# Edge-gated graph layer with GRU update, batch norm and residual

A Trainium2 kernel in raw Bass, and a series of changes to it. Each change is traced through the code, then its result is given.

The kernel first walks the nodes in chunks of 512: rows of `x` are normalised, transposed and passed through Relu into `hbuf`, and the tensor engine turns them into rows of `node_table` in HBM and into `dst_score`. The same loop turns edge ids into the columns `src_cols` and `dst_cols` and zeroes `agg`. The edges are then taken in turns of 16 tiles of 128: Pool gathers table rows by `idx_ring`, the scalar engine makes sigmoid gates, the vector engine makes masks, the tensor engine sums into a ring of four PSUM slots, and the vector engine adds each sum to a 128-column window of `agg`. GRU blocks are worked off inside these turns behind a count of complete blocks; batch norm, transposition back and the residual follow. Each engine runs its own instruction stream, and counted semaphores order every hand-over and every reuse of a buffer.

## The inputs

The reference program's inputs, by name, type and shape:

~~~text
x: float32 [12500, 128]
src: int32 [400000]
dst: int32 [400000]
L0_gnn_W_msg: float32 [128, 128]
L0_gnn_b_msg: float32 [128]
L0_gnn_W_att: float32 [256, 1]
L0_gnn_b_att: float32 [1]
L0_gnn_W_ih: float32 [384, 128]
L0_gnn_b_ih: float32 [384]
L0_gnn_W_hh: float32 [384, 128]
L0_gnn_b_hh: float32 [384]
L0_gnn_gamma: float32 [128]
L0_gnn_beta: float32 [128]
~~~

## The kernel

This version passes the check below. Parts that the changes do not touch are left out, as marked.

~~~python
from contextlib import ExitStack
import concourse.bass as bass
from concourse import mybir
F32 = mybir.dt.float32
I32 = mybir.dt.int32
U32 = mybir.dt.uint32
ALU = mybir.AluOpType
ACT = mybir.ActivationFunctionType
AX_X = mybir.AxisListType.X
ENGINE = mybir.EngineType
P = 128
SLOTS = 16
RING = 4
LAG = 2
CHUNK = 512
TPC = CHUNK // P
PER_TURN = 4
EPS = 1e-5
BOUNDED = "node ids and counts of blocks: 0 to the number of nodes by their definition"
def up(n, m):
    return -(-n // m) * m
def tiles_of(width):
    return [(j, min(P, width - j * P)) for j in range(-(-width // P))]
def earlier(turn, j, k):
    return (j - k, turn + 1) if j >= k else (j - k + SLOTS, turn)
def uses(turn, b, ring):
    return turn * (PER_TURN // ring) + b // ring
def back(turn, b, k):
    return (turn, b - k) if b >= k else (turn - 1, b - k + PER_TURN)
def wait_reuse(engine, semaphore, times):
    if not (isinstance(times, int) and times == 0):
        engine.wait_ge(semaphore, times)
def gnn_program(nc, x, src, dst, W_msg, b_msg, W_att, b_att, W_ih, b_ih, W_hh, b_hh, gamma, beta, out):
    NODES, D = x.shape
    EDGES = src.shape[0]
    assert D == P and EDGES % P == 0
    TILES = EDGES // P
    ROWS = next(r for r in range(P, 0, -1) if TILES % r == 0)
    COLS = TILES // ROWS
    STEPS = up(TILES, SLOTS)
    TURNS = STEPS // SLOTS
    EXTRA = up((NODES - 1) // P, SLOTS)
    EXTRA_TURNS = EXTRA // SLOTS
    assert EXTRA <= P and 0 < TILES % SLOTS
    ROW = D + 1
    REC = SLOTS + 4
    READY = SLOTS
    PAD = NODES + P
    CHUNKS = -(-NODES // CHUNK)
    LAST = NODES - (CHUNKS - 1) * CHUNK
    FULL_TURNS = (CHUNKS - 1) // PER_TURN
    assert (CHUNKS - 1) % PER_TURN == 0 and FULL_TURNS > 2
    assert COLS == CHUNKS
    BLOCKS = -(-NODES // P)
    X_PARTS = CHUNKS // 5
    LAST_BLOCK = NODES - (BLOCKS - 1) * P
    table = nc.dram_tensor("node_table", (NODES, ROW), F32, kind="Internal").ap()
    hT_dram = nc.dram_tensor("hT_spill", (P, NODES), F32, kind="Internal").ap()
    ex_starts_dram = nc.dram_tensor("extra_starts", (EXTRA, 1), I32, kind="Internal").ap()
    def width_of(c):
        return LAST if isinstance(c, int) and c == CHUNKS - 1 else CHUNK
    with ExitStack() as ctx:
        def sb(name, shape, dt=F32):
            return ctx.enter_context(nc.sbuf_tensor(name, shape, dt))
        def sem(name):
            return ctx.enter_context(nc.semaphore(name))
        def sems(name, n):
            return [sem(f"{name}{i}") for i in range(n)]
# ... lines 69 to 130 left out
        ps = ctx.enter_context(nc.psum_tensor("ps", [P, 8, 512], F32))
        def ps_rows(b, j):
            return ps[:, 2 + 2 * b + j // 2, (j % 2) * 256:(j % 2) * 256 + ROW]
        def ps_slot(j):
            return ps[:, j % RING, 0:P]
        R_SUM, Z_SUM, I_N, H_N = (slice(g * P, (g + 1) * P) for g in range(4))
# ... lines 137 to 160 left out
        rows_summed = sems("rows_summed", 2)
        score_summed = sem("score_summed")
        rows_done = sems("rows_done", 2)
        score_done = sem("score_done")
        table_stored = sems("table_stored", 2)
        h_stored = sems("h_stored", 2)
        edges_made = sems("edges_made", 2)
        edges_turned = sem("edges_turned")
        edges_kept = sem("edges_kept")
        idx_first = sem("idx_first")
        idx_ready = sems("idx_ready", SLOTS // RING)
        gathered = sems("gathered", SLOTS)
        mask_ready = sems("mask_ready", SLOTS)
        summed = sems("summed", SLOTS)
        gates_ready = sem("gates_ready")
        steps_added = sem("steps_added")
        prefix_made = sem("prefix_made")
        prefix_summed = sem("prefix_summed")
        ex_counted = sem("ex_counted")
# ... lines 180 to 206 left out
        o_stored = sems("o_stored", 4)
        def record(turn, engine):
            _, values = nc.values_load_multi_w_load_instructions(
                records[0:1, bass.ds(turn, 1), 0:SLOTS + 1].rearrange("o t r -> o (t r)"), engines=[engine],
                min_val=0, max_val=NODES, skip_runtime_bounds_check_because=BOUNDED)
            return values
        def any_extra(eng, engine):
            _, (total,) = nc.values_load_multi_w_load_instructions(
                more_all[0:1, 0:1], engines=[engine], min_val=0, max_val=EXTRA,
                skip_runtime_bounds_check_because=BOUNDED)
            register = eng.alloc_register(f"extra_steps_{engine.name}")
            eng.reg_mov(register, total)
            return eng.If_ne(register, 0)
        block = ctx.enter_context(nc.Block())
        @block.sync
        def _(sp):
            def load_x(turn, b):
                c = PER_TURN * turn + b
                wait_reuse(sp, z_first_done[b], turn)
                wait_reuse(sp, z_rest_done[b], turn)
                if width_of(c) == CHUNK:
                    sp.dma_start(xbuf[:, b, :, :], x[bass.ds(c * CHUNK, CHUNK), :].rearrange("(t p) d -> p t d", p=P)
                                 ).then_inc(x_loaded[b], 16)
                else:
                    for j, n in tiles_of(LAST):
                        sp.dma_start(xbuf[0:n, b, j, :], x[c * CHUNK + j * P:c * CHUNK + j * P + n, :]
                                     ).then_inc(x_loaded[b], 16)
            def load_edges(turn, b):
                c = PER_TURN * turn + b
                done = uses(turn, b, 2) - 1
                wait_reuse(sp, edges_made[b % 2], max(done, 0) if isinstance(turn, int) else done)
                for i, edges in enumerate((src, dst)):
                    sp.dma_start(edge_int[:, b, i, :], edges.rearrange("(p c e) -> p c e", c=COLS, e=P)[
                        :, bass.ds(c, 1), :].rearrange("p o e -> p (o e)")).then_inc(edges_loaded[b], 16)
            def store_h(turn, b):
                c = PER_TURN * turn + b
                sp.wait_ge(h_done[b % 2], uses(turn, b, 2) + 1)
                sp.dma_start(hT_dram[:, bass.ds(c * CHUNK, width_of(c))], hbuf[:, b % 2, 0:width_of(c)]
                             ).then_inc(h_stored[b % 2], 16)
            def store_rows(turn, b):
                c = PER_TURN * turn + b
                sp.wait_ge(rows_done[b % 2], uses(turn, b, 2) + 1)
                if width_of(c) == CHUNK:
                    sp.dma_start(table[bass.ds(c * CHUNK, CHUNK), :].rearrange("(t p) d -> p t d", p=P),
                                 rows_out[:, b % 2, :, :]).then_inc(table_stored[b % 2], 16)
                else:
                    for j, n in tiles_of(LAST):
                        sp.dma_start(table[c * CHUNK + j * P:c * CHUNK + j * P + n, :],
                                     rows_out[0:n, b % 2, j, :]).then_inc(table_stored[b % 2], 16)
            def iteration(turn, b):
                c = PER_TURN * turn + b
                known = isinstance(turn, int)
                if not known or c + 2 < CHUNKS:
                    load_edges(*((turn, b + 2) if b + 2 < PER_TURN else (turn + 1, b + 2 - PER_TURN)))
                if not known or c + 3 < CHUNKS:
                    load_x(*((turn, b + 3) if b + 3 < PER_TURN else (turn + 1, b + 3 - PER_TURN)))
                if not known or 0 <= c - 2 < CHUNKS:
                    store_h(*back(turn, b, 2))
                if not known or 0 <= c - 3 < CHUNKS:
                    store_rows(*back(turn, b, 3))
# ... lines 267 to 282 left out
            rest = dst[whole * SLOTS * P:EDGES].rearrange("(o j e) -> o j e", o=1, e=P)
            sp.wait_ge(consts_made, 10)
            with nc.allow_non_contiguous_dma(reason="one destination per tile of edges"):
                sp.dma_start(first_i[:, :], by_row[:, :, 0]).then_inc(firsts_loaded, 16)
# ... lines 287 to 313 left out
            with sp.Fori(0, BLOCKS - 1) as c:
                sp.wait_ge(block_free, c + 1)
                sp.dma_start(h_blk[:, :], hT_dram[:, bass.ds(c * P, P)]).then_inc(h_loaded, 16)
            sp.wait_ge(block_free, BLOCKS)
            sp.dma_start(h_blk[:, 0:LAST_BLOCK], hT_dram[:, NODES - LAST_BLOCK:NODES]).then_inc(h_loaded, 16)
            def store_out(turn, b):
                c = PER_TURN * turn + b
                sp.wait_ge(o_done[b], turn + 1)
                if width_of(c) == CHUNK:
                    sp.dma_start(out[bass.ds(c * CHUNK, CHUNK), :].rearrange("(t p) d -> p t d", p=P),
                                 xbuf[:, b, :, :]).then_inc(o_stored[b], 16)
                else:
                    for j, n in tiles_of(LAST):
                        sp.dma_start(out[c * CHUNK + j * P:c * CHUNK + j * P + n, :], xbuf[0:n, b, j, :]
                                     ).then_inc(o_stored[b], 16)
# ... lines 329 to 331 left out
            store_out(FULL_TURNS, 0)
            sp.wait_ge(o_stored[0], 16 * (FULL_TURNS + len(tiles_of(LAST))))
            for b in range(1, PER_TURN):
                sp.wait_ge(o_stored[b], 16 * FULL_TURNS)
        @block.gpsimd
        def _(pool):
            nc.gpsimd.memset(eps[:, :], EPS).then_inc(consts_made, 1)
            nc.gpsimd.memset(b_table[:, D:ROW], 0.0).then_inc(consts_made, 1)
            nc.gpsimd.memset(ones[:, :], 1.0).then_inc(consts_made, 1)
            nc.gpsimd.iota(lane[:, :], [[1, P]], base=0, channel_multiplier=0,
                           allow_small_or_imprecise_dtypes=True).then_inc(consts_made, 1)
            nc.gpsimd.iota(lane_p[:, :], [[0, 1]], base=0, channel_multiplier=1,
                           allow_small_or_imprecise_dtypes=True).then_inc(consts_made, 1)
            pool.wait_ge(consts_made, 5)
            nc.gpsimd.affine_select(out=ident[:, :], in_=ones[:, :], compare_op=ALU.is_equal, fill=0.0, base=0,
                                    pattern=[[1, P]], channel_multiplier=-1).then_inc(consts_made, 1)
            nc.gpsimd.affine_select(out=before[:, :], in_=ones[:, :], compare_op=ALU.is_gt, fill=0.0, base=0,
                                    pattern=[[1, P]], channel_multiplier=-1).then_inc(consts_made, 1)
            nc.gpsimd.memset(src_cols[:, TILES:], 0.0).then_inc(consts_made, 1)
            nc.gpsimd.memset(dst_cols[:, TILES:], -1.0).then_inc(consts_made, 1)
            nc.gpsimd.memset(records[:, TURNS - 1:, :], NODES).then_inc(consts_made, 1)
            def iteration(turn, b):
                c = PER_TURN * turn + b
                known = isinstance(turn, int)
                if not known or c < CHUNKS:
                    pool.wait_ge(edges_loaded[b], 32 * (turn + 1))
                    wait_reuse(pool, edges_turned, max(c - 1, 0) if known else c - 1)
                    pool.sem_inc(waits_passed, 1)
                    nc.gpsimd.tensor_copy(edge_f[:, b % 2, 0, :], edge_int[:, b, 0, :])
                    nc.gpsimd.tensor_scalar(edge_f[:, b % 2, 1, :], edge_int[:, b, 1, :], edge_int[:, b, 1, 0:1], None,
                                            ALU.subtract).then_inc(edges_made[b % 2], 1)
                if not known or 0 <= c - 1 < CHUNKS:
                    t1, b1 = back(turn, b, 1)
                    r1, n = b1 % 2, tiles_of(width_of(c - 1))[0][1]
                    pool.wait_ge(rstd_done[r1], uses(t1, b1, 2) + 1)
                    wait_reuse(pool, z_turned[r1], uses(t1, b1, 2))
                    pool.sem_inc(waits_passed, 1)
                    nc.gpsimd.tensor_scalar(zbuf[0:n, r1, 0, :], xbuf[0:n, b1, 0, :], mv[0:n, r1, 0, 0:1],
                                            rstd[0:n, r1, 0:1], ALU.subtract, ALU.mult).then_inc(z_first_done[b1], 1)
            for b in range(PER_TURN):
                iteration(0, b)
            with pool.Fori(1, FULL_TURNS) as turn:
                for b in range(PER_TURN):
                    iteration(turn, b)
            for b in range(2):
                iteration(FULL_TURNS, b)
            last_stores = 16 * (CHUNKS // 2 + len(tiles_of(LAST)))
            def gather(j):
                nc.gpsimd.indirect_dma_start(
                    row_ring[:, j, :], None, table,
                    bass.IndirectOffsetOnAxis(ap=idx_ring[:, j:j + 1], axis=0)).then_inc(gathered[j], 16)
            def steps(turn):
                for j in range(SLOTS):
                    pool.wait_ge(table_stored[0], last_stores)
                    pool.wait_ge(idx_ready[j // RING], turn)
                    pool.wait_ge(summed[j], turn)
                    gather(j)
            pool.wait_ge(table_stored[0], last_stores)
            pool.wait_ge(table_stored[1], 16 * (CHUNKS // 2))
            for j in range(SLOTS):
                pool.wait_ge(idx_first, 1)
                gather(j)
            with pool.Fori(1, TURNS) as turn:
                steps(turn)
            pool.wait_ge(more_totalled, 2)
            with any_extra(pool, ENGINE.Pool):
                pool.wait_ge(ex_idx_made, 1)
                for i, edges in enumerate((src, dst)):
                    nc.gpsimd.indirect_dma_start(
                        ex_int[0:EXTRA, i, :], None, edges.rearrange("(t e) -> t e", e=P),
                        bass.IndirectOffsetOnAxis(ap=ex_idx[0:EXTRA, :], axis=0)).then_inc(ex_gathered, 16)
                pool.wait_ge(ex_idx_first, 1)
                with pool.Fori(TURNS, TURNS + EXTRA_TURNS) as turn:
                    steps(turn)
        @block.scalar
        def _(act):
            def iteration(turn, b):
                c = PER_TURN * turn + b
                known = isinstance(turn, int)
                r = b % 2
                if not known or 0 <= c - 2 < CHUNKS:
                    w = width_of(c - 2)
                    act.wait_ge(z_turned[r], uses(turn, b, 2))
                    if not known or c >= 4:
                        act.wait_ge(h_stored[r], 16 * (uses(turn, b, 2) - 1))
                        act.wait_ge(rows_summed[r], uses(turn, b, 2) - 1)
                    nc.scalar.activation(hbuf[:, r, 0:w], ps[:, r, 0:w], ACT.Relu).then_inc(h_done[r], 1)
                if not known or 0 <= c - 3 < CHUNKS:
                    d, w = c - 3, width_of(c - 3)
                    act.wait_ge(score_summed, d + 1)
                    nc.scalar.activation(dst_score[:, bass.ds(d * CHUNK, w)], ps[:, 6, 0:w], ACT.Identity,
                                         bias=b_att_all[:, 0:1]).then_inc(score_done, 1)
                if not known or 0 <= c - 2 < CHUNKS:
                    d = c - 2
                    act.wait_ge(edges_turned, d + 1)
                    for i, cols in enumerate((src_cols, dst_cols)):
                        last = nc.scalar.copy(cols[:, 0:TILES].rearrange("e (p c) -> e c p", c=COLS)[:, bass.ds(d, 1), :],
                                              ps[:, 7, i * P:i * P + ROWS].unsqueeze(1))
                    last.then_inc(edges_kept, 1)
                if not known or c < CHUNKS:
                    n = len(tiles_of(width_of(c)))
                    act.wait_ge(mv_done[r], uses(turn, b, 2) + 1)
                    if not known or c >= 2:
                        act.wait_ge(rstd_done[r], uses(turn, b, 2))
                    nc.scalar.activation(std[:, r, 0:n], mv[:, r, 0:n, 1], ACT.Sqrt, bias=eps[:, 0:1]
                                         ).then_inc(std_done[r], 1)
                    if width_of(c) == CHUNK:
                        nc.scalar.mul(agg[:, bass.ds(c * CHUNK, CHUNK)].rearrange("p (t d) -> p t d", d=P),
                                      ones[:, :].unsqueeze(1).broadcast_to((P, TPC, P)), 0.0).then_inc(agg_zeroed, 1)
                    else:
                        for a in range(c * CHUNK, PAD, P):
                            last = nc.scalar.mul(agg[:, a:min(a + P, PAD)], ones[:, 0:min(P, PAD - a)], 0.0)
                        last.then_inc(agg_zeroed, 1)
            act.wait_ge(consts_made, 10)
            act.wait_ge(table_consts, 16 * 5)
            for b in range(PER_TURN):
                iteration(0, b)
            with act.Fori(1, FULL_TURNS) as turn:
                for b in range(PER_TURN):
                    iteration(turn, b)
            for b in range(PER_TURN):
                iteration(FULL_TURNS, b)
            nc.scalar.mul(dst_score[:, NODES:PAD], ones[:, 0:PAD - NODES], 0.0).then_inc(score_done, 1)
            act.wait_ge(edges_kept, COLS)
            nc.scalar.copy(idx_ring[:, :], src_cols[:, 0:SLOTS]).then_inc(idx_first, 1)
            act.wait_ge(records_made, 1)
            act.wait_ge(score_done, CHUNKS + 1)
            def gate(turn, j, start):
                act.wait_ge(gathered[j], 16 * (turn + 1))
                if j % RING == RING - 1:
                    first = j + 1 - RING
                    nc.scalar.copy(idx_ring[:, first:j + 1], src_cols[:, bass.ds((turn + 1) * SLOTS + first, RING)]
                                   ).then_inc(idx_ready[j // RING], 1)
                k, times = earlier(turn, j, RING)
                wait_reuse(act, mask_ready[k], times)
                nc.scalar.activation(gate_ring[:, j % RING, :], dst_score[:, bass.ds(start, P)], ACT.Sigmoid,
                                     bias=row_ring[:, j, D:ROW]).then_inc(gates_ready, 1)
            def gru_rz(c, w):
                act.wait_ge(gru_summed, c + 1)
                nc.scalar.activation(r_blk[:, 0:w], ps[:, 7, R_SUM][:, 0:w], ACT.Sigmoid, bias=b_rz[:, 0:1]
                                     ).then_inc(r_done, 1)
                nc.scalar.activation(z_blk[:, 0:w], ps[:, 7, Z_SUM][:, 0:w], ACT.Sigmoid, bias=b_rz[:, 1:2]
                                     ).then_inc(z_gate_done, 1)
            def gru_n(c, w):
                act.wait_ge(u_done, c + 1)
                nc.scalar.activation(n_blk[:, 0:w], t_blk[:, 0:w], ACT.Tanh, bias=b_gates[:, 2:3]).then_inc(n_done, 1)
            blocks_through = act.alloc_register("act_blocks_through")
            act.reg_mov(blocks_through, 0)
            act.wait_ge(gates_kept, 3)
            starts = record(0, ENGINE.Activation)
            for j in range(SLOTS):
                gate(0, j, starts[j])
            with act.Fori(1, TURNS) as turn:
                starts = record(turn, ENGINE.Activation)
                for j in range(SLOTS):
                    gate(turn, j, starts[j])
                    if j == SLOTS // 2 - 2:
                        with act.If_lt(blocks_through, starts[READY]):
                            gru_rz(act.snap(blocks_through, min_val=0, max_val=BLOCKS - 2), P)
                    if j == SLOTS // 2 + 2:
                        with act.If_lt(blocks_through, starts[READY]):
                            gru_n(act.snap(blocks_through, min_val=0, max_val=BLOCKS - 2), P)
                            act.reg_add(blocks_through, blocks_through, 1)
            with any_extra(act, ENGINE.Activation):
                act.wait_ge(ex_kept, 1)
                nc.scalar.copy(idx_ring[:, :], src_cols[:, STEPS:STEPS + SLOTS]).then_inc(ex_idx_first, 1)
                act.wait_ge(ex_records, 16)
                with act.Fori(TURNS, TURNS + EXTRA_TURNS) as turn:
                    starts = record(turn, ENGINE.Activation)
                    for j in range(SLOTS):
                        gate(turn, j, starts[j])
            act.wait_ge(agg_complete, 1)
            for k in range(X_PARTS):
                a = k * 5 * CHUNK
                if a + 5 * CHUNK <= NODES:
                    act.dma_start(x_again[:, k * 5 * TPC:(k + 1) * 5 * TPC, :],
                                  x[a:a + 5 * CHUNK, :].rearrange("(t p) d -> p t d", p=P)).then_inc(x_back, 16)
                else:
                    whole = NODES // P
                    act.dma_start(x_again[:, k * 5 * TPC:whole, :],
                                  x[a:whole * P, :].rearrange("(t p) d -> p t d", p=P)).then_inc(x_back, 16)
                    act.dma_start(x_again[0:NODES - whole * P, whole, :], x[whole * P:NODES, :]
# ... lines 514 to 522 left out
            def scale_step(turn, b):
                c, r = PER_TURN * turn + b, b % 2
                w = width_of(c)
                wait_reuse(act, y_turned[r], uses(turn, b, 2))
                nc.scalar.activation(hbuf[:, r, 0:w], agg[:, bass.ds(c * CHUNK, w)], ACT.Identity,
                                     bias=bn[:, 3:4], scale=bn[:, 2:3]).then_inc(y_done[r], 1)
# ... lines 529 to 535 left out
        def _(dve):
            line = [0]
            def link(ins):
                line[0] += 1
                ins.then_inc(dve_line, 1)
                dve.wait_ge(dve_line, line[0])
            def iteration(turn, b):
                c = PER_TURN * turn + b
                known = isinstance(turn, int)
                if not known or c < CHUNKS:
                    tiles, r = tiles_of(width_of(c)), b % 2
                    dve.wait_ge(x_loaded[b], 16 * (turn + (1 if width_of(c) == CHUNK else len(tiles))))
                    for j, n in tiles:
                        last = nc.vector.bn_stats(stats[0:n, r, j, :], xbuf[0:n, b, j, :])
                    last.then_inc(stats_done[r], 1)
                    if not known or c >= 2:
                        t2, b2 = back(turn, b, 2)
                        dve.wait_ge(z_first_done[b2], t2 + 1)
                    dve.wait_ge(stats_done[r], uses(turn, b, 2) + 1)
                    dve.sem_inc(waits_passed, 1)
                    for j, n in tiles:
                        last = nc.vector.bn_aggr(mv[0:n, r, j, :], stats[0:n, r, j, :])
                    last.then_inc(mv_done[r], 1)
                if not known or 0 <= c - 1 < CHUNKS:
                    t1, b1 = back(turn, b, 1)
                    r1, tiles = b1 % 2, tiles_of(width_of(c - 1))
                    dve.wait_ge(std_done[r1], uses(t1, b1, 2) + 1)
                    nc.vector.reciprocal(rstd[:, r1, 0:len(tiles)], std[:, r1, 0:len(tiles)]
                                         ).then_inc(rstd_done[r1], 1)
                    dve.wait_ge(rstd_done[r1], uses(t1, b1, 2) + 1)
                    wait_reuse(dve, z_turned[r1], uses(t1, b1, 2))
                    dve.sem_inc(waits_passed, 1)
                    for j, n in tiles[1:]:
                        last = nc.vector.tensor_scalar(zbuf[0:n, r1, j, :], xbuf[0:n, b1, j, :],
                                                       mv[0:n, r1, j, 0:1], rstd[0:n, r1, j:j + 1],
                                                       ALU.subtract, ALU.mult)
                    last.then_inc(z_rest_done[b1], 1)
                if not known or 0 <= c - 3 < CHUNKS:
                    t3, b3 = back(turn, b, 3)
                    d, r = c - 3, b3 % 2
                    dve.wait_ge(rows_summed[r], uses(t3, b3, 2) + 1)
                    if not known or d >= 2:
                        dve.wait_ge(table_stored[r], 16 * uses(t3, b3, 2))
                    if width_of(d) == CHUNK:
                        for half in range(2):
                            last = nc.vector.tensor_tensor(
                                rows_out[:, r, 2 * half:2 * half + 2, :],
                                ps[:, 2 + 2 * r + half, :].rearrange("p (t d) -> p t d", t=2)[:, :, 0:ROW],
                                b_table[:, :].unsqueeze(1).broadcast_to((P, 2, ROW)), ALU.add)
                    else:
                        for j, n in tiles_of(LAST):
                            last = nc.vector.tensor_tensor(rows_out[0:n, r, j, :], ps_rows(r, j)[0:n, :],
                                                           b_table[0:n, :], ALU.add)
                    last.then_inc(rows_done[r], 1)
            iteration(0, 0)
            dve.wait_ge(consts_made, 10)
            dve.wait_ge(table_consts, 16 * 5)
            nc.vector.tensor_scalar(w_att_dst_wide[:, :], ones[:, :], w_att_dst[:, 0:1], None, ALU.mult
                                    ).then_inc(wide_made, 1)
            for c in range(1, 2 * PER_TURN):
                iteration(c // PER_TURN, c % PER_TURN)
            with dve.Fori(2, FULL_TURNS) as turn:
                for b in range(PER_TURN):
                    iteration(turn, b)
            for b in range(PER_TURN):
                iteration(FULL_TURNS, b)
            dve.wait_ge(firsts_loaded, 32)
            link(nc.vector.tensor_tensor(more_i[:, :], last_i[:, :], first_i[:, :], ALU.subtract))
            link(nc.vector.tensor_scalar(more_i[:, :], more_i[:, :], P.bit_length() - 1, None, ALU.arith_shift_right))
            link(nc.vector.tensor_copy(more_f[:, :], more_i[:, :]))
            nc.vector.tensor_reduce(more_row[:, :], more_f[:, :], AX_X, ALU.add).then_inc(more_counted, 1)
            dve.wait_ge(more_totalled, 1)
            nc.vector.tensor_copy(more_all[0:1, :], ps[0:1, 7, 0:1])
            link(nc.vector.tensor_scalar(none_more[0:1, :], ps[0:1, 7, 0:1], 0.5, None, ALU.is_lt))
            dve.wait_ge(records_loaded, 16 * (SLOTS + 1))
            ready = records[0:1, 0:TURNS, READY]
            link(nc.vector.tensor_scalar(ready, records[0:1, 0:TURNS, 0], P.bit_length() - 1, None,
                                         ALU.arith_shift_right))
            nc.vector.tensor_scalar(ready, ready, float(BLOCKS - 2), none_more[0:1, 0:1], ALU.min, ALU.mult
                                    ).then_inc(records_made, 1)
            nc.vector.tensor_copy(row_before[0:1, :], none_more[0:1, :]).then_inc(more_totalled, 1)
            dve.wait_ge(gru_consts, 16 * 10)
            nc.vector.tensor_tensor(b_rz[:, :], b_gates[:, 0:2], b_gates[:, 3:5], ALU.add).then_inc(gates_kept, 1)
            for g in range(2):
                dve.wait_ge(gates_turned, g + 1)
                nc.vector.tensor_copy(gates[:, 3 * g:3 * g + 3, :],
                                      ps[:, 5 + g, 0:3 * P].rearrange("p (g d) -> p g d", d=P)).then_inc(gates_kept, 1)
            nc.vector.memset(bn[:, 0:4], 0.0).then_inc(block_free, 1)
            def mask(turn, j):
                dve.wait_ge(gates_ready, turn * SLOTS + (j + 1))
                k, times = earlier(turn, j, RING)
                wait_reuse(dve, summed[k], times)
                nc.vector.scalar_tensor_tensor(
                    out=mask_ring[:, j % RING, :], in0=lane[:, :], scalar=dst_cols[:, bass.ds(turn * SLOTS + j, 1)],
                    in1=gate_ring[:, j % RING, :], op0=ALU.is_equal, op1=ALU.mult).then_inc(mask_ready[j], 1)
            def add(turn, j, start):
                dve.wait_ge(summed[j], turn + 1)
                wait_reuse(dve, steps_added, turn * SLOTS + j)
                window = agg[:, bass.ds(start, P)]
                nc.vector.tensor_tensor(window, ps_slot(j), window, ALU.add).then_inc(steps_added, 1)
            def gru_tu(c, w):
                dve.wait_ge(r_done, c + 1)
                dve.wait_ge(z_gate_done, c + 1)
                nc.vector.scalar_tensor_tensor(out=t_blk[:, 0:w], in0=ps[:, 7, H_N][:, 0:w], scalar=b_gates[:, 5:6],
                                               in1=r_blk[:, 0:w], op0=ALU.add, op1=ALU.mult).then_inc(t_done, 1)
                dve.wait_ge(t_done, c + 1)
                nc.vector.tensor_tensor(t_blk[:, 0:w], ps[:, 7, I_N][:, 0:w], t_blk[:, 0:w], ALU.add
                                        ).then_inc(u_done, 1)
            def gru_new(c, w):
                dve.wait_ge(n_done, c + 1)
                dve.wait_ge(h_loaded, 16 * (c + 1))
                new = agg[:, bass.ds(c * P, w)]
                nc.vector.tensor_tensor(t_blk[:, 0:w], h_blk[:, 0:w], n_blk[:, 0:w], ALU.subtract).then_inc(d_done, 1)
                dve.wait_ge(d_done, c + 1)
                nc.vector.tensor_tensor(t_blk[:, 0:w], z_blk[:, 0:w], t_blk[:, 0:w], ALU.mult).then_inc(e_done, 1)
                dve.wait_ge(e_done, c + 1)
                nc.vector.tensor_tensor(new, n_blk[:, 0:w], t_blk[:, 0:w], ALU.add).then_inc(new_done, 1)
                dve.wait_ge(new_done, c + 1)
                nc.vector.bn_stats(bn_all[:, bass.ds(c, 1), :].rearrange("p o s -> p (o s)"), new
                                   ).then_inc(block_free, 1)
            blocks_through = dve.alloc_register("dve_blocks_through")
            dve.reg_mov(blocks_through, 0)
            dve.wait_ge(agg_zeroed, CHUNKS)
            dve.wait_ge(edges_kept, COLS)
            dve.wait_ge(records_made, 1)
            starts = record(0, ENGINE.DVE)
            for j in range(SLOTS):
                mask(0, j)
                add(0, j, starts[j])
            with dve.Fori(1, TURNS) as turn:
                starts = record(turn, ENGINE.DVE)
                for j in range(SLOTS):
                    mask(turn, j)
                    if j >= LAG:
                        add(turn, j - LAG, starts[j - LAG])
                    if j == SLOTS // 2:
                        with dve.If_lt(blocks_through, starts[READY]):
                            gru_tu(dve.snap(blocks_through, min_val=0, max_val=BLOCKS - 2), P)
                    if j == SLOTS // 2 + 4:
# ... lines 675 to 677 left out
                for j in range(SLOTS - LAG, SLOTS):
                    add(turn, j, starts[j])
            with any_extra(dve, ENGINE.DVE):
                nc.vector.tensor_tensor_scan(more_sum[:, :], ones[0:ROWS, 0:COLS], more_f[:, :], 0.0, ALU.mult, ALU.add
                                             ).then_inc(prefix_made, 1)
# ... lines 683 to 712 left out
                nc.vector.tensor_copy(src_cols[:, STEPS:STEPS + EXTRA], ps[:, 6, 0:EXTRA])
                nc.vector.tensor_copy(dst_cols[:, STEPS:STEPS + EXTRA], ps[:, 6, P:P + EXTRA]).then_inc(ex_kept, 1)
                dve.wait_ge(ex_records, 16)
                dve.wait_ge(ex_kept, 1)
# ... lines 717 to 737 left out
            def out_step(turn, b):
                c, r = PER_TURN * turn + b, b % 2
                dve.wait_ge(y_turned[r], uses(turn, b, 2) + 1)
                wait_reuse(dve, o_stored[b], 16 * turn)
                if width_of(c) == CHUNK:
                    last = nc.vector.tensor_tensor(xbuf[:, b, :, :], ps[:, r, :].rearrange("p (t d) -> p t d", d=D),
                                                   x_again[:, bass.ds(c * TPC, TPC), :], ALU.add)
                else:
                    for j, n in tiles_of(LAST):
                        last = nc.vector.tensor_tensor(xbuf[0:n, b, j, :], ps[0:n, r, j * P:(j + 1) * P],
                                                       x_again[0:n, c * TPC + j, :], ALU.add)
                last.then_inc(o_done[b], 1)
            dve.wait_ge(x_back, 16 * (X_PARTS + 1))
            for b in range(PER_TURN):
# ... lines 752 to 757 left out
        def _(pe):
            def iteration(turn, b):
                c = PER_TURN * turn + b
                known = isinstance(turn, int)
                t1, b1 = back(turn, b, 1)
                t2, b2 = back(turn, b, 2)
                if not known or 0 <= c - 1 < CHUNKS:
                    r1 = b1 % 2
                    pe.wait_ge(z_first_done[b1], t1 + 1)
                    pe.wait_ge(z_rest_done[b1], t1 + 1)
                    wait_reuse(pe, h_done[r1], uses(t1, b1, 2))
                    for j, n in tiles_of(width_of(c - 1)):
                        last = nc.tensor.transpose(ps[:, r1, j * P:j * P + n], zbuf[0:n, r1, j, :], ident[0:n, 0:n])
                    last.then_inc(z_turned[r1], 1)
                if not known or 0 <= c - 2 < CHUNKS:
                    r2, w = b2 % 2, width_of(c - 2)
                    pe.wait_ge(h_done[r2], uses(t2, b2, 2) + 1)
                    wait_reuse(pe, score_done, c - 2)
                    nc.tensor.matmul(ps[:, 6, 0:w], w_att_dst_wide[:, :], hbuf[:, r2, 0:w],
                                     start=True, stop=True).then_inc(score_summed, 1)
                if not known or 0 <= c - 1 < CHUNKS:
                    pe.wait_ge(edges_made[r1], uses(t1, b1, 2) + 1)
                    wait_reuse(pe, edges_kept, c - 1)
                    for i in range(2):
                        last = nc.tensor.transpose(ps[:, 7, i * P:i * P + ROWS], edge_f[:, r1, i, :],
                                                   ident[0:ROWS, 0:ROWS])
                    last.then_inc(edges_turned, 1)
                if not known or 0 <= c - 2 < CHUNKS:
                    wait_reuse(pe, rows_done[r2], uses(t2, b2, 2))
                    for j, n in tiles_of(w):
                        last = nc.tensor.matmul(ps_rows(r2, j)[0:n, :], hbuf[:, r2, j * P:j * P + n], w_table[:, :],
                                                start=True, stop=True)
                    last.then_inc(rows_summed[r2], 1)
            pe.wait_ge(consts_made, 10)
            iteration(0, 0)
            pe.wait_ge(wide_made, 1)
# ... lines 794 to 808 left out
            for g in range(2):
                for i in range(3):
                    last = nc.tensor.transpose(ps[:, 5 + g, i * P:(i + 1) * P], gates_nat[:, 3 * g + i, :], ident[:, :])
                last.then_inc(gates_turned, 1)
            pe.wait_ge(gates_kept, 3)
            pe.wait_ge(more_totalled, 2)
            pe.wait_ge(records_made, 1)
            def scatter(turn, j):
                pe.wait_ge(mask_ready[j], turn + 1)
                if j >= RING:
                    pe.wait_ge(steps_added, turn * SLOTS + (j + 1 - RING))
                elif not isinstance(turn, int):
                    pe.wait_ge(steps_added, turn * SLOTS - (RING - 1 - j))
                nc.tensor.matmul(ps_slot(j), row_ring[:, j, 0:D], mask_ring[:, j % RING, :],
                                 start=True, stop=True).then_inc(summed[j], 1)
            def gru(c, w):
                pe.wait_ge(h_loaded, 16 * (c + 1))
                pe.wait_ge(block_free, c + 1)
                a, h = agg[:, bass.ds(c * P, w)], h_blk[:, 0:w]
                for g, part in enumerate((R_SUM, Z_SUM)):
                    nc.tensor.matmul(ps[:, 7, part][:, 0:w], gates[:, 3 + g, :], h, start=True, stop=False)
                    nc.tensor.matmul(ps[:, 7, part][:, 0:w], gates[:, g, :], a, start=False, stop=True)
                nc.tensor.matmul(ps[:, 7, H_N][:, 0:w], gates[:, 5, :], h, start=True, stop=True)
                nc.tensor.matmul(ps[:, 7, I_N][:, 0:w], gates[:, 2, :], a, start=True, stop=True
                                 ).then_inc(gru_summed, 1)
# ... lines 834 to 837 left out
            with pe.Fori(1, TURNS) as turn:
# ... lines 839 to 841 left out
                for j in range(SLOTS):
                    scatter(turn, j)
                    if j == 1:
                        with pe.If_lt(blocks_through, complete):
                            pe.wait_ge(steps_added, turn * SLOTS)
                            gru(pe.snap(blocks_through, min_val=0, max_val=BLOCKS - 2), P)
                            pe.reg_add(blocks_through, blocks_through, 1)
            with any_extra(pe, ENGINE.PE):
# ... lines 850 to 857 left out
                for i in range(2):
                    last = nc.tensor.transpose(ps[:, 6, i * P:i * P + EXTRA], ex_f[0:EXTRA, i, :],
                                               ident[0:EXTRA, 0:EXTRA])
                last.then_inc(ex_turned, 1)
                with pe.Fori(TURNS, TURNS + EXTRA_TURNS) as turn:
                    for j in range(SLOTS):
# ... lines 864 to 868 left out
            def back_step(turn, b):
                c, r = PER_TURN * turn + b, b % 2
                pe.wait_ge(y_done[r], uses(turn, b, 2) + 1)
                if not isinstance(turn, int) or c >= 2:
                    t2, b2 = back(turn, b, 2)
                    pe.wait_ge(o_done[b2], t2 + 1)
                for j, n in tiles_of(width_of(c)):
                    last = nc.tensor.transpose(ps[0:n, r, j * P:(j + 1) * P], hbuf[:, r, j * P:j * P + n], ident[:, :])
                last.then_inc(y_turned[r], 1)
            for b in range(PER_TURN):
                back_step(0, b)
# ... lines 880 to 883 left out
_INS = ['x', 'src', 'dst', 'L0_gnn_W_msg', 'L0_gnn_b_msg', 'L0_gnn_W_att', 'L0_gnn_b_att', 'L0_gnn_W_ih',
        'L0_gnn_b_ih', 'L0_gnn_W_hh', 'L0_gnn_b_hh', 'L0_gnn_gamma', 'L0_gnn_beta']
def kernel(**inputs):
# ... lines 887 to 892 left out
    for name in _INS:
        a = _np.ascontiguousarray(inputs[name])
        arrays[f"in_{name}_dram"] = a
        args.append(nc.dram_tensor(f"in_{name}_dram", a.shape, _mybir.dt.from_np(a.dtype), kind="ExternalInput").ap())
    shape = inputs['x'].shape
    args.append(nc.dram_tensor("out_0_dram", shape, _mybir.dt.float32, kind="ExternalOutput").ap())
# ... lines 899 to 902 left out
~~~

## The check

Each version is built for the chip and then run in the instruction-level simulator with its race detector on. The run must end, and the outputs must be finite and agree with the reference within bounds. A version can fail by a data race (a PSUM bank conflict among them), a semaphore race, a deadlock, NaN or inf, wrong values, a read of memory that it has not written, or a refusal by the build. The simulator fills memory that was never written with NaN and refuses most reads of bytes that still belong to an earlier tile.

## Change 1, to the kernel above

~~~diff
--- before.py
+++ after.py
@@ -478,10 +478,7 @@
             blocks_through = act.alloc_register("act_blocks_through")
             act.reg_mov(blocks_through, 0)
             act.wait_ge(gates_kept, 3)
-            starts = record(0, ENGINE.Activation)
-            for j in range(SLOTS):
-                gate(0, j, starts[j])
-            with act.Fori(1, TURNS) as turn:
+            with act.Fori(0, TURNS) as turn:
                 starts = record(turn, ENGINE.Activation)
                 for j in range(SLOTS):
                     gate(turn, j, starts[j])
~~~

The change drops the scalar engine's separate first turn of `gate` calls and starts its `Fori` at 0, so the body with the `gru_rz` and `gru_n` branches also covers turn 0. Two things are to be checked: whether `starts[READY]` leaves both branches untaken in turn 0, and whether `gate`'s `mask_ready` waits, now computed from the loop's `turn`, ask for the right counts there.

`ready` is the first destination of a turn's first tile, shifted right by `P.bit_length() - 1`, which is 7, capped at `BLOCKS - 2` and multiplied by `none_more`. The kernel takes destinations in ascending order, since `more_i` is a tile's last minus its first, so turn 0 begins with the smallest one. Any node from 0 to 127 shifts to 0. With `COLS == CHUNKS`, 128·ROWS·CHUNKS edges fall on at most 4·CHUNKS blocks, on average at least 32·ROWS each. For a graph with an edge into its first block, `starts[READY]` is 0, `blocks_through` is 0, and 0 < 0 enters neither `If_lt`.

`gate` takes its wait from `earlier(turn, j, RING)`. For j from 4 to 15 this is `mask_ready[j - 4]` at `turn + 1`, in turn 0 a count of 1, which frees the `gate_ring` slot used four steps before. For j from 0 to 3 it is `mask_ready[j + 12]` at `turn`. The loop value is no int, so a wait for 0 is issued, and a semaphore counting up from 0 meets it; those four slots have no earlier reader.

Verdict: it passes the check.

Result: the version passed the check.

## Change 2, on top of change 1

~~~diff
--- before.py
+++ after.py
@@ -49,7 +49,7 @@
     CHUNKS = -(-NODES // CHUNK)
     LAST = NODES - (CHUNKS - 1) * CHUNK
     FULL_TURNS = (CHUNKS - 1) // PER_TURN
-    assert (CHUNKS - 1) % PER_TURN == 0 and FULL_TURNS > 2
+    assert (CHUNKS - 1) % PER_TURN == 0 and FULL_TURNS > 1
     assert COLS == CHUNKS
     BLOCKS = -(-NODES // P)
     X_PARTS = CHUNKS // 5
@@ -360,6 +360,8 @@
                     nc.gpsimd.tensor_copy(edge_f[:, b % 2, 0, :], edge_int[:, b, 0, :])
                     nc.gpsimd.tensor_scalar(edge_f[:, b % 2, 1, :], edge_int[:, b, 1, :], edge_int[:, b, 1, 0:1], None,
                                             ALU.subtract).then_inc(edges_made[b % 2], 1)
+                    width = CHUNK if width_of(c) == CHUNK else PAD - (CHUNKS - 1) * CHUNK
+                    nc.gpsimd.memset(agg[:, bass.ds(c * CHUNK, width)], 0.0).then_inc(agg_zeroed, 1)
                 if not known or 0 <= c - 1 < CHUNKS:
                     t1, b1 = back(turn, b, 1)
                     r1, n = b1 % 2, tiles_of(width_of(c - 1))[0][1]
@@ -383,7 +385,7 @@
             def steps(turn):
                 for j in range(SLOTS):
                     pool.wait_ge(table_stored[0], last_stores)
-                    pool.wait_ge(idx_ready[j // RING], turn)
+                    pool.wait_ge(idx_ready[j // RING], turn + 1)
                     pool.wait_ge(summed[j], turn)
                     gather(j)
             pool.wait_ge(table_stored[0], last_stores)
@@ -589,9 +591,9 @@
             dve.wait_ge(table_consts, 16 * 5)
             nc.vector.tensor_scalar(w_att_dst_wide[:, :], ones[:, :], w_att_dst[:, 0:1], None, ALU.mult
                                     ).then_inc(wide_made, 1)
-            for c in range(1, 2 * PER_TURN):
-                iteration(c // PER_TURN, c % PER_TURN)
-            with dve.Fori(2, FULL_TURNS) as turn:
+            for b in range(1, PER_TURN):
+                iteration(0, b)
+            with dve.Fori(1, FULL_TURNS) as turn:
                 for b in range(PER_TURN):
                     iteration(turn, b)
             for b in range(PER_TURN):
@@ -627,7 +629,7 @@
                     in1=gate_ring[:, j % RING, :], op0=ALU.is_equal, op1=ALU.mult).then_inc(mask_ready[j], 1)
             def add(turn, j, start):
                 dve.wait_ge(summed[j], turn + 1)
-                wait_reuse(dve, steps_added, turn * SLOTS + j)
+                dve.wait_ge(steps_added, turn * SLOTS + j)
                 window = agg[:, bass.ds(start, P)]
                 nc.vector.tensor_tensor(window, ps_slot(j), window, ALU.add).then_inc(steps_added, 1)
             def gru_tu(c, w):
@@ -655,11 +657,7 @@
             dve.wait_ge(agg_zeroed, CHUNKS)
             dve.wait_ge(edges_kept, COLS)
             dve.wait_ge(records_made, 1)
-            starts = record(0, ENGINE.DVE)
-            for j in range(SLOTS):
-                mask(0, j)
-                add(0, j, starts[j])
-            with dve.Fori(1, TURNS) as turn:
+            with dve.Fori(0, TURNS) as turn:
                 starts = record(turn, ENGINE.DVE)
                 for j in range(SLOTS):
                     mask(turn, j)
~~~

The change folds peeled vector-engine turns into loops, adds a Pool `memset` of `agg` beside the scalar zeroing, and makes `steps` wait for `turn + 1` on `idx_ready`. Two things are to be checked: whether `agg_zeroed` at `CHUNKS` implies that both engines have finished writing `agg`, and whether `idx_ready` can reach `turn + 1` without needing the gathers that wait for it.

Every chunk of `agg` now has two writers, Pool's `nc.gpsimd.memset(agg[:, bass.ds(c * CHUNK, width)], 0.0)` and the scalar engine's `nc.scalar.mul`. Before chunk 0 the scalar engine waits for `consts_made` at 10, `table_consts` at 80 and `mv_done[0]` at 1. Pool's ten constants all precede its memset, and the vector engine reaches `mv_done[0]` through `x_loaded[0]` and its own `stats_done[0]`. Besides its own `consts_made` at 5, Pool waits only for `edges_loaded[0]` at 32. The Trainium skill, "Trainium Architecture — The Big Picture", lets engines synchronise only through semaphores, so two writes to the same 512 columns stand unordered: a data race. Both store 0.0, so this pair alone would harm no chip. `agg_zeroed` collects 2·CHUNKS increments, so CHUNKS of them do not prove that either engine has finished.

`idx_ready[0]` rises once per turn, in `gate` at j = 3. `steps(1)` asks for 2 before `gather(0)`, while the second rise lies behind `gathered[0]` at 32, which that gather must supply. This circle is a second fault, but it stands after the chunk loops; chunk 0's writes come first.

Verdict: it fails with a data race.

Result: the version failed with a data race.

~~~text
RaceCondition: Single-core race (core 0)
WRITE(agg) without proper synchronization with prior op WRITE(agg) which is Pool instruction #18, but this WRITE is only synchronized with Pool instructions through #15.
Prior Instruction I-433 :  PL Memset out=[dt.float32@agg_set:[[12628, 128], [1, 512]]] mode=Const constant=0  update:S[agg_zeroed]++1
Current Instruction I-872 : ACT Activation out=[dt.float32@agg_set:[[12628, 128], [1, 512]]] in=[dt.float32@ones_set:[[128, 128], [0, 4], [1, 128]], 0, 0, 0] func=ActivationFunctionType.Identity  update:S[agg_zeroed]++1
~~~

## Change 3, on top of change 1

~~~diff
--- before.py
+++ after.py
@@ -49,7 +49,7 @@
     CHUNKS = -(-NODES // CHUNK)
     LAST = NODES - (CHUNKS - 1) * CHUNK
     FULL_TURNS = (CHUNKS - 1) // PER_TURN
-    assert (CHUNKS - 1) % PER_TURN == 0 and FULL_TURNS > 2
+    assert (CHUNKS - 1) % PER_TURN == 0 and FULL_TURNS > 1
     assert COLS == CHUNKS
     BLOCKS = -(-NODES // P)
     X_PARTS = CHUNKS // 5
@@ -167,7 +167,6 @@
         edges_made = sems("edges_made", 2)
         edges_turned = sem("edges_turned")
         edges_kept = sem("edges_kept")
-        idx_first = sem("idx_first")
         idx_ready = sems("idx_ready", SLOTS // RING)
         gathered = sems("gathered", SLOTS)
         mask_ready = sems("mask_ready", SLOTS)
@@ -360,6 +359,8 @@
                     nc.gpsimd.tensor_copy(edge_f[:, b % 2, 0, :], edge_int[:, b, 0, :])
                     nc.gpsimd.tensor_scalar(edge_f[:, b % 2, 1, :], edge_int[:, b, 1, :], edge_int[:, b, 1, 0:1], None,
                                             ALU.subtract).then_inc(edges_made[b % 2], 1)
+                    width = CHUNK if width_of(c) == CHUNK else PAD - (CHUNKS - 1) * CHUNK
+                    nc.gpsimd.memset(agg[:, bass.ds(c * CHUNK, width)], 0.0).then_inc(agg_zeroed, 1)
                 if not known or 0 <= c - 1 < CHUNKS:
                     t1, b1 = back(turn, b, 1)
                     r1, n = b1 % 2, tiles_of(width_of(c - 1))[0][1]
@@ -383,13 +384,13 @@
             def steps(turn):
                 for j in range(SLOTS):
                     pool.wait_ge(table_stored[0], last_stores)
-                    pool.wait_ge(idx_ready[j // RING], turn)
+                    pool.wait_ge(idx_ready[j // RING], turn + 1)
                     pool.wait_ge(summed[j], turn)
                     gather(j)
             pool.wait_ge(table_stored[0], last_stores)
             pool.wait_ge(table_stored[1], 16 * (CHUNKS // 2))
             for j in range(SLOTS):
-                pool.wait_ge(idx_first, 1)
+                pool.wait_ge(idx_ready[j // RING], 1)
                 gather(j)
             with pool.Fori(1, TURNS) as turn:
                 steps(turn)
@@ -400,7 +401,7 @@
                     nc.gpsimd.indirect_dma_start(
                         ex_int[0:EXTRA, i, :], None, edges.rearrange("(t e) -> t e", e=P),
                         bass.IndirectOffsetOnAxis(ap=ex_idx[0:EXTRA, :], axis=0)).then_inc(ex_gathered, 16)
-                pool.wait_ge(ex_idx_first, 1)
+                pool.wait_ge(ex_idx_first, SLOTS)
                 with pool.Fori(TURNS, TURNS + EXTRA_TURNS) as turn:
                     steps(turn)
         @block.scalar
@@ -435,13 +436,6 @@
                         act.wait_ge(rstd_done[r], uses(turn, b, 2))
                     nc.scalar.activation(std[:, r, 0:n], mv[:, r, 0:n, 1], ACT.Sqrt, bias=eps[:, 0:1]
                                          ).then_inc(std_done[r], 1)
-                    if width_of(c) == CHUNK:
-                        nc.scalar.mul(agg[:, bass.ds(c * CHUNK, CHUNK)].rearrange("p (t d) -> p t d", d=P),
-                                      ones[:, :].unsqueeze(1).broadcast_to((P, TPC, P)), 0.0).then_inc(agg_zeroed, 1)
-                    else:
-                        for a in range(c * CHUNK, PAD, P):
-                            last = nc.scalar.mul(agg[:, a:min(a + P, PAD)], ones[:, 0:min(P, PAD - a)], 0.0)
-                        last.then_inc(agg_zeroed, 1)
             act.wait_ge(consts_made, 10)
             act.wait_ge(table_consts, 16 * 5)
             for b in range(PER_TURN):
@@ -453,7 +447,9 @@
                 iteration(FULL_TURNS, b)
             nc.scalar.mul(dst_score[:, NODES:PAD], ones[:, 0:PAD - NODES], 0.0).then_inc(score_done, 1)
             act.wait_ge(edges_kept, COLS)
-            nc.scalar.copy(idx_ring[:, :], src_cols[:, 0:SLOTS]).then_inc(idx_first, 1)
+            for q in range(SLOTS // RING):
+                nc.scalar.copy(idx_ring[:, q * RING:(q + 1) * RING], src_cols[:, q * RING:(q + 1) * RING]
+                               ).then_inc(idx_ready[q], 1)
             act.wait_ge(records_made, 1)
             act.wait_ge(score_done, CHUNKS + 1)
             def gate(turn, j, start):
@@ -491,7 +487,8 @@
                             act.reg_add(blocks_through, blocks_through, 1)
             with any_extra(act, ENGINE.Activation):
                 act.wait_ge(ex_kept, 1)
-                nc.scalar.copy(idx_ring[:, :], src_cols[:, STEPS:STEPS + SLOTS]).then_inc(ex_idx_first, 1)
+                for j in range(SLOTS):
+                    nc.scalar.copy(idx_ring[:, j:j + 1], src_cols[:, STEPS + j:STEPS + j + 1]).then_inc(ex_idx_first, 1)
                 act.wait_ge(ex_records, 16)
                 with act.Fori(TURNS, TURNS + EXTRA_TURNS) as turn:
                     starts = record(turn, ENGINE.Activation)
@@ -585,13 +582,12 @@
                                                            b_table[0:n, :], ALU.add)
                     last.then_inc(rows_done[r], 1)
             iteration(0, 0)
-            dve.wait_ge(consts_made, 10)
             dve.wait_ge(table_consts, 16 * 5)
             nc.vector.tensor_scalar(w_att_dst_wide[:, :], ones[:, :], w_att_dst[:, 0:1], None, ALU.mult
                                     ).then_inc(wide_made, 1)
-            for c in range(1, 2 * PER_TURN):
-                iteration(c // PER_TURN, c % PER_TURN)
-            with dve.Fori(2, FULL_TURNS) as turn:
+            for b in range(1, PER_TURN):
+                iteration(0, b)
+            with dve.Fori(1, FULL_TURNS) as turn:
                 for b in range(PER_TURN):
                     iteration(turn, b)
             for b in range(PER_TURN):
@@ -627,7 +623,7 @@
                     in1=gate_ring[:, j % RING, :], op0=ALU.is_equal, op1=ALU.mult).then_inc(mask_ready[j], 1)
             def add(turn, j, start):
                 dve.wait_ge(summed[j], turn + 1)
-                wait_reuse(dve, steps_added, turn * SLOTS + j)
+                dve.wait_ge(steps_added, turn * SLOTS + j)
                 window = agg[:, bass.ds(start, P)]
                 nc.vector.tensor_tensor(window, ps_slot(j), window, ALU.add).then_inc(steps_added, 1)
             def gru_tu(c, w):
@@ -655,11 +651,7 @@
             dve.wait_ge(agg_zeroed, CHUNKS)
             dve.wait_ge(edges_kept, COLS)
             dve.wait_ge(records_made, 1)
-            starts = record(0, ENGINE.DVE)
-            for j in range(SLOTS):
-                mask(0, j)
-                add(0, j, starts[j])
-            with dve.Fori(1, TURNS) as turn:
+            with dve.Fori(0, TURNS) as turn:
                 starts = record(turn, ENGINE.DVE)
                 for j in range(SLOTS):
                     mask(turn, j)
~~~

The change moves `agg` zeroing to Pool, replaces `idx_first` with `idx_ready`, splits the `ex_idx_first` copy by column, folds vector-engine turns into loops, and removes that engine's `consts_made` wait. Two things are to be checked: whether the `idx_ready` counts match the `idx_ring` refills in every turn, and whether `ones` is ordered before the vector engine reads it for `w_att_dst_wide`.

The scalar engine fills `idx_ring` in four copies, each raising one `idx_ready[q]` to 1, and Pool's first gathers wait for 1. `gate(0, 3)` refills columns 0 to 3 for turn 1 and raises `idx_ready[0]` to 2, and `steps(1)` asks for `turn + 1`, which is 2. Each later turn adds one to both sides, so the counts match. In the extra branch sixteen copies raise `ex_idx_first` to 16, the `SLOTS` that Pool awaits.

`ones` is written by Pool's `nc.gpsimd.memset(ones[:, :], 1.0)`, which signals through `consts_made`. The vector engine reads it in the `tensor_scalar` that writes `w_att_dst_wide`. What it has awaited by then is `x_loaded[0]` and `stats_done[0]` in `iteration(0, 0)`, then `table_consts` at 80. The first comes from SP's loads, the second from itself, and the third counts five DMA completions; the scalar engine awaits `consts_made` and `table_consts` as two separate counts. In `iteration(0, 0)` the wait on `z_first_done` is skipped, since c is 0. No awaited count covers the memset, so the read of `ones` races with Pool's write, and a chip could multiply by stale bytes.

Verdict: it fails with a data race.

Result: the version failed with a data race.

~~~text
RaceCondition: Single-core race (core 0)
READ(ones) without proper synchronization with prior op WRITE(ones) which is Pool instruction #7, but this READ is only synchronized with Pool instructions through #4.
Prior Instruction I-420 :  PL Memset out=[dt.float32@ones_set:[[128, 128], [1, 128]]] mode=Const constant=1065353216  update:S[consts_made]++1
Current Instruction I-1593 : DVE TensorScalarPtr wait:S[table_consts]>=80 out=[dt.float32@w_att_dst_wide_set:[[128, 128], [1, 128]]] in=[dt.float32@ones_set:[[128, 128], [1, 128]], dt.float32@w_att_dst_set:[[1, 128], [1, 1]]] op0=AluOpType.mult reverse0=False op1=AluOpType.bypass reverse1=False apply_transpose=False is_tensor_scalar_addr=False is_scalar_tensor_tensor=False is_tensor_tensor_scan=False negate_second_output=False  update:S[wide_made]++1
~~~
